# A change to a kernel

A Trainium2 kernel in raw Bass. Each change is traced through the code before it is run; then its result is given, and at the end why.

## The inputs

From the reference program:

~~~python
kernel_name = 'mk_seq_postln_d1_jaxref_r4_a0f94d'
_drawn_inputs = setup_inputs
def setup_inputs(seed: int=0):
    np.random.seed(seed)
    _w = jnp.asarray
    def _L0_attn_setup():
        import math
        import jax, jax.numpy as jnp
        import numpy as np
        D = 256
        NH = 16
        DH = D // NH
        def _rope(q, k, base=10000.0):
            half = q.shape[-1] // 2
            freqs = jnp.arange(half, dtype=q.dtype) / half
            theta = 1.0 / base ** freqs
            t = jnp.arange(q.shape[-2], dtype=q.dtype)
            ang = t[:, None] * theta[None, :]
            cos = jnp.cos(ang)[None, None, :, :]
            sin = jnp.sin(ang)[None, None, :, :]
            def rot(x):
                x1, x2 = (x[..., :half], x[..., half:])
                return jnp.concatenate([x1 * cos - x2 * sin, x1 * sin + x2 * cos], axis=-1)
            return (rot(q), rot(k))
        key = jax.random.key(seed)
        k1, k2, k3 = jax.random.split(key, 3)
        x = jax.random.normal(k1, (2, 512, D), dtype=jnp.float32)
        s = 1.0 / math.sqrt(D)
        W_qkv = jax.random.normal(k2, (D, 3 * D), dtype=jnp.float32) * s
        W_o = jax.random.normal(k3, (D, D), dtype=jnp.float32) * s
        return {'x': x, 'W_qkv': W_qkv, 'W_o': W_o}
    _L0_attn_in = _L0_attn_setup()
    def _L0_ffn_setup():
        import jax, jax.numpy as jnp
        import numpy as np
        IN_DIM = 256
        OUT_DIM = 256
        NUM_EXPERTS = 8
        TOP_K = 2
        key = jax.random.key(seed)
        ks = jax.random.split(key, 5)
        s = 1.0 / np.sqrt(IN_DIM)
        x = jax.random.normal(ks[0], (4, 512, IN_DIM), dtype=jnp.float32)
        Wg = jax.random.uniform(ks[1], (IN_DIM, NUM_EXPERTS), jnp.float32, -s, s)
        bg = jnp.zeros((NUM_EXPERTS,), jnp.float32)
        We = jax.random.uniform(ks[2], (NUM_EXPERTS, OUT_DIM, IN_DIM), jnp.float32, -s, s)
        be = jax.random.uniform(ks[3], (NUM_EXPERTS, OUT_DIM), jnp.float32, -s, s)
        return {'x': x, 'Wg': Wg, 'bg': bg, 'We': We, 'be': be}
    _L0_ffn_in = _L0_ffn_setup()
    _d = {'L0_attn_x': _L0_attn_in['x'], 'L0_attn_W_qkv': _L0_attn_in['W_qkv'], 'L0_attn_W_o': _L0_attn_in['W_o'], 'L0_ffn_Wg': _L0_ffn_in['Wg'], 'L0_ffn_bg': _L0_ffn_in['bg'], 'L0_ffn_We': _L0_ffn_in['We'], 'L0_ffn_be': _L0_ffn_in['be']}
    _x0 = _d['L0_attn_x']
    _d['L0_attn_x'] = jax.random.normal(jax.random.fold_in(jax.random.key(seed), 1), (16, 1024, 256), dtype=_x0.dtype)
    del _x0
    return _d
def setup_inputs(seed=0):
    import zlib
    import numpy as np
    out = dict(_drawn_inputs(seed))
    spreads = {'L0_ffn_bg': (0.0, 0.1)}
    factors = {}
    for name, (base, spread) in spreads.items():
        noise = np.random.default_rng([zlib.crc32(name.encode()), seed]).standard_normal(out[name].shape)
        drawn = base * np.exp(spread * noise) if base else spread * noise
        out[name] = jnp.asarray(drawn.astype(out[name].dtype))
    for name, factor in factors.items():
        out[name] = (out[name] * factor).astype(out[name].dtype)
    return out
~~~

## The kernel

This version passes the check below. Parts that the changes do not touch are left out, as marked.

~~~python
from contextlib import ExitStack
import numpy as np
import concourse.bass as bass
from concourse import mybir
F32 = mybir.dt.float32
F32R = mybir.dt.float32r
BF16 = mybir.dt.bfloat16
I32 = mybir.dt.int32
ALU = mybir.AluOpType
ACT = mybir.ActivationFunctionType
AX = mybir.AxisListType
P = 128
B, T, D = 16, 1024, 256
NH = 16
DH = D // NH
NE = 8
TILES = T // P
CH = 512
KT = D // P
QUAD = 4
SLOTS = NH // QUAD
ITEMS = 12
ITEM = [(kb, qc) for qc in range(T // CH) for kb in range(CH // P * (qc + 1))]
HALF = P // DH
TERMS = ((0, 0), (0, 1), (1, 0), (1, 1), (0, 2), (2, 0))
ROWS = len(TERMS) * DH
MROWS = ROWS + 3
VW = DH + 1
VQ = TILES * QUAD * VW + 32 - VW
EPS = 1e-5
FAR = -1e38
SENTINEL = 3e38
MAGIC = 0x5F3759DF
NB = 3
DMA = 16
BITEM = [(qt, kc) for kc in range(T // CH) for qt in range(CH // P * kc, TILES)]
LOADS = 2 * len(TERMS) * DMA
W_LOADS = 9
CONST_P, CONST_V = 5, 4
SWAP = [(i // DH) * DH + (i + DH // 2) % DH for i in range(32)]
# ... lines 41 to 46 stand in the diff
    ahead = seg in ("pre", "first", "mid")
    attend = seg in ("first", "mid", "last")
    behind = seg in ("mid", "last", "post")
    at = [[] for _ in range(SLOTS * ITEMS)]
# ... lines 51 to 93 stand in the diff
            if s + 1 < SLOTS:
                at[ITEMS * s + ITEMS + 1].append(("YT", s, 1))
# ... lines 96 to 151 stand in the diff
    for seg in ("mid", "pre"):
        steps = [s for s in plan(seg) if s[0] in BANKED]
        for n, step in enumerate(steps):
            out["pre" if seg == "pre" else "run", step] = n % NB
    return out
BANK = banks()
def bank(seg, step):
    return BANK["pre" if seg == "pre" else "run", step]
def ledger():
    book = {}
    def add(name, seg, step):
        book.setdefault((name, seg), []).append(step)
    for seg in SEGMENTS:
        for step in plan(seg):
# ... lines 166 to 171 left out
                add(f"stack{stack_of(seg, step)}", seg, step)
            if step[0] == "MT":
                add(f"maxrow{stack_of(seg, step)}", seg, step)
            if step[0] == "XL":
                add(f"x_loaded{step[1] % 2}", seg, step)
            for _ in range(LINKS.get(step[0], 0)):
# ... lines 178 to 183 stand in the diff
def stack_of(seg, step):
    kind, s = step[:2]
    if seg == "pre" or kind == "ST":
        return s
    return (s + {"LOAD": 3, "B": 2, "MT": 2}[kind]) % SLOTS
BOOK = ledger()
class Count:
    def __init__(self, seg, turn=None):
        self.seg, self.turn = seg, turn
    def from_start(self, name, offset, per=1):
        n = offset
        for seg in SEGMENTS[:SEGMENTS.index(self.seg)]:
            n += len(BOOK.get((name, seg), ())) * (NMID if seg == "mid" else 1)
        stride = len(BOOK.get((name, self.seg), ())) * per
        return self.turn * stride + n * per if self.seg == "mid" else n * per
    def at(self, name, step, per=1):
        here = BOOK[name, self.seg]
        return self.from_start(name, len(here) - here[::-1].index(step), per)
    def below(self, name, step, back=1, per=1):
        here = BOOK[name, self.seg]
        return self.from_start(name, here.index(step) + 1 - back, per)
    def so_far(self, name, step, per=1):
        n = 0
        for other in plan(self.seg):
            if other == step:
                break
            n += other in BOOK.get((name, self.seg), ())
        return self.from_start(name, n, per)
    def prev(self, name, step, per=1):
        before = SEGMENTS[:SEGMENTS.index(self.seg)]
# ... lines 214 to 224 left out
def attention_moe_kernel(nc, x, w_qkv, w_o, w_gate, b_gate, w_exp, b_exp, rot_cos, rot_sin, out):
# ... lines 226 to 228 left out
    with ExitStack() as ctx:
        def sb(name, shape, dt=F32):
            return ctx.enter_context(nc.sbuf_tensor(name, shape, dt))
# ... lines 232 to 237 left out
        wgate = sb("wgate_sb", [P, KT, NE])
        wgate_hi = sb("wgate_hi", [P, KT, P], F32R)
        wgate_lo = sb("wgate_lo", [P, KT, P], F32R)
        bgate = sb("bgate_sb", [P, 1])
        cos = sb("cos_sb", [P, T])
# ... lines 243 to 255 stand in the diff
        v_now = sb("v_now", [P, SLOTS, VQ])
        maxima = sb("maxima", [P, 2, QUAD * TILES])
        maxima_hi = sb("maxima_hi", [P, 2, QUAD * TILES // 2])
        maxrow = sb("maxrow", [QUAD * TILES, 3, P], BF16)
        maxrow_err = sb("maxrow_err", [QUAD * TILES, P])
        weights = sb("weights", [P, 2, QUAD, CH])
# ... lines 262 to 268 stand in the diff
        newton = sb("newton", [P, 8, 4])
        newton_i = sb("newton_i", [P, 2, 4], I32)
        zT_hi = sb("zT_hi", [P, KT, CH], F32R)
        zT_lo = sb("zT_lo", [P, KT, CH], F32R)
        narrow = sb("narrow", [P, CH + D])
# ... lines 274 to 280 left out
        gate_e = sb("gate_e", [P, 4, NE])
        picked = sb("picked", [P, 4, NE])
        chosen = sb("chosen", [P, 4, NE])
        gate_sum = sb("gate_sum", [P, 2, 4])
        gates = sb("gates", [P, 4, NE])
# ... lines 286 to 292 stand in the diff
        full = [sem(f"bank{i}_full") for i in range(NB)]
        free = [sem(f"bank{i}_free") for i in range(NB)]
        def v_heads(buf, s):
            return buf[:, s, 0:TILES * QUAD * VW].rearrange("p (b h v) -> p b h v", b=TILES, h=QUAD)
        def filled(eng, c, step):
            b = bank(c.seg, step)
            eng.wait_ge(full[b], c.at(f"bank{b}", step))
        def emptied(eng, c, step, prev=False):
# ... lines 301 to 318 left out
        def _(sp):
            for dst, src in ((wqkv[:, :, :], w_qkv.rearrange("(k p) n -> p k n", p=P)),
# ... lines 321 to 327 left out
                sp.dma_start(dst, src).then_inc(S["w_loaded"], DMA)
            def wait_all(*waits):
                for n, (name, value) in enumerate(waits):
                    sp.wait_ge(S[name], value)
                    if n + 1 < len(waits):
                        sp.sem_inc(S["sp_waits"], 1)
            def work(c, batch, kind, *a):
                step = (kind, *a)
                if kind == "XL":
                    (j,) = a
                    if j >= 2:
                        emptied(sp, c, ("XT", j - 2))
# ... lines 340 to 347 stand in the diff
                        waits += [(f"stack{n}", c.from_start(f"stack{n}", 0, LOADS)) for n in ((0, 1), (2,))[s]]
                        if s == 1:
# ... lines 350 to 356 stand in the diff
                    n = stack_of(c.seg, step)
                    if c.seg != "pre" and s == 0:
# ... lines 359 to 365 stand in the diff
                        waits.append(("scores_ready", c.from_start("scores_ready", 0)))
                    wait_all(*waits)
                    for t, parts_qk in enumerate(TERMS):
                        for which, stack in enumerate((q_stack, k_stack)):
                            src = scratch[which, parts_qk[which], QUAD * n:QUAD * (n + 1)]
                            sp.dma_start(stack[DH * t:DH * (t + 1), n, :, :], src.rearrange("h d t -> d h t")) \
                              .then_inc(S[f"stack{n}"], DMA)
                elif kind == "MT":
                    n = stack_of(c.seg, step)
                    sp.wait_ge(S["maxrows_ready"], c.at("maxrows_ready", step))
                    for part in range(3):
                        dst = q_stack[ROWS + part:ROWS + part + 1, n, :, :]
                        sp.dma_start(dst.rearrange("o h (t q) -> o (h t) q", q=P), maxrow[:, part, :]) \
                          .then_inc(S[f"maxrow{n}"], DMA)
                elif kind == "XR":
                    (g,) = a
                    sp.dma_start(z[:, g], x_d[batch - 1, :, 4 * g:4 * g + 4, :]).then_inc(S[f"resid_loaded{g}"], DMA)
                elif kind == "N2A":
                    (g,) = a
                    sp.wait_ge(S["normed"], c.at("normed", step))
                    sp.dma_start(out_d[batch - 1, :, 4 * g:4 * g + 4, :], z[:, g]).then_inc(S["stored"], DMA)
                elif kind == "END" and ("stored", c.seg) in BOOK:
                    sp.wait_ge(S["stored"], c.at("stored", ("N2A", 1), DMA))
                    sp.sem_inc(S["sp_waits"], 1)
            run(sp, work)
# ... lines 391 to 404 stand in the diff
            pool.wait_ge(S["w_loaded"], W_LOADS * DMA)
            pool.wait_ge(S["const_p"], CONST_P)
            def work(c, batch, kind, *a):
                step = (kind, *a)
                if kind == "ROPE":
                    s, k = a
                    x1, ch = rope[:, k % 2], k // 2
                    pool.wait_ge(S["swapped"], c.at("swapped", step))
                    pool.tensor_tensor(x1, x1, cos[:, ch * CH:(ch + 1) * CH], ALU.mult)
                    pool.tensor_tensor(rope_swap[:, :], rope_swap[:, :], sin[:, ch * CH:(ch + 1) * CH], ALU.mult) \
# ... lines 415 to 420 stand in the diff
                        if s < SLOTS - 1:
                            emptied(pool, c, ("VP", TILES // 2 - 1))
                        if c.seg != "pre":
                            pool.wait_ge(S["attended"], c.at("attended", ("PV", ITEMS * s + ITEMS - 1)))
                    pool.sem_inc(S["pool_waits"], 1)
                    pool.tensor_copy(v_heads(v_now, s), v_heads(v_next, s)).then_inc(S["values_copied"], 1)
            run(pool, work)
        @block.scalar
        def _(act):
            def work(c, batch, kind, *a):
                step = (kind, *a)
                b = bk[bank(c.seg, step)] if kind in BANKED else None
                fr = free[bank(c.seg, step)] if kind in BANKED else None
                if kind == "XT":
                    (j,) = a
                    filled(act, c, step)
                    act.activation(xT[:, :, 2 * P * j:2 * P * (j + 1)], b[:, :].rearrange("p (k n) -> p k n", k=KT),
                                   ACT.Copy).then_inc(fr, 1)
                elif kind == "QK":
# ... lines 440 to 447 stand in the diff
                    if j == 0 and c.seg == "pre":
                        act.wait_ge(S["const_p"], CONST_P)
                    if j == 0 and c.seg != "pre":
                        act.wait_ge(S["values_copied"], c.at("values_copied", ("VCOPY", SLOTS - 1)))
                    for tt in range(2):
                        kb = 2 * j + tt
                        dst = v_next[:, :, kb * QUAD * VW:(kb + 1) * QUAD * VW]
# ... lines 455 to 457 left out
                    last.then_inc(fr, 1)
                elif kind == "ST":
# ... lines 460 to 462 left out
                    if c.seg == "first" and n == 0 and p == 0:
                        act.wait_ge(S["w_split"], 1)
                    act.wait_ge(S["scores_ready"], c.at("scores_ready", step))
                    if p == 0:
                        if n >= 2:
                            act.wait_ge(S["attended"], c.at("attended", ("PV", n - 2)))
                        elif c.seg != "first":
                            act.wait_ge(S["attended"], c.from_start("attended", n))
                    act.activation(weights[:, n % 2, 2 * p:2 * p + 2, c0:CH], st[p][:, :, c0:CH], ACT.Exp,
                                   scale=DH ** -0.5).then_inc(S["weights_ready"], 1)
                elif kind == "YE":
                    s, qc = a
                    act.wait_ge(S["attended"], c.at("attended", ("PV", ITEMS * s + (3, ITEMS - 1)[qc])))
# ... lines 476 to 486 left out
                    act.activation(head_out[:, :], pv[:, :], ACT.Copy).then_inc(S["head_out_ready"], 1)
                elif kind == "HT":
                    g, kt = a
                    filled(act, c, step)
                    if g:
                        emptied(act, c, ("WO", 0, 1))
# ... lines 493 to 499 stand in the diff
                    last.then_inc(S["normed"], 1)
                elif kind == "ZT":
                    g, kt = a
                    filled(act, c, step)
                    if g:
                        emptied(act, c, ("MOE", 0, 3, NE // 2 - 1))
                    act.activation(zT_hi[:, kt], b[:, :], ACT.Copy).then_inc(S["hi_ready"], 1)
                elif kind == "GL":
                    filled(act, c, step)
                    act.activation(logitsT[:, :], b[0:NE, :], ACT.Identity, bias=bgate[0:NE, :]).then_inc(fr, 1)
# ... lines 510 to 512 left out
                elif kind == "GT":
# ... lines 514 to 517 left out
                    act.activation(gatesT[:, :], b[0:NE, :], ACT.Copy).then_inc(fr, 1)
            act.wait_ge(S["w_loaded"], W_LOADS * DMA)
            run(act, work)
        @block.vector
        def _(dve):
            linked = [0]
            def link(c, step, ins):
                if linked[0] is None or linked[1:] != [c.seg, step]:
                    linked[:] = [0, c.seg, step]
                linked[0] += 1
                ins.then_inc(S["link"], 1)
                here = BOOK["link", c.seg]
                dve.wait_ge(S["link"], c.from_start("link", here.index(step) + linked[0]))
            def hold():
                dve.sem_inc(S["dve_waits"], 1)
            dve.memset(q_stack[:, :, :, :], 0.0).then_inc(S["zeroed_v"], 1)
            dve.memset(k_stack[:, :, :, :], 0.0).then_inc(S["zeroed_v"], 1)
            dve.memset(wgate_hi[:, :, :].bitcast(F32), 0.0).then_inc(S["zeroed_v"], 1)
            dve.memset(wgate_lo[:, :, :].bitcast(F32), 0.0).then_inc(S["zeroed_v"], 1)
# ... lines 537 to 543 stand in the diff
            for kt in range(KT):
                w = weights[:, kt].rearrange("p a n -> p (a n)")
                dve.tensor_copy(wexp_hi[:, kt], w).then_inc(S["hi_split"], 1)
                dve.tensor_copy(wgate_hi[:, kt, 0:NE], wgate[:, kt]).then_inc(S["hi_split"], 1)
            dve.wait_ge(S["hi_split"], 2 * KT)
            for kt in range(KT):
                w = weights[:, kt].rearrange("p a n -> p (a n)")
                dve.tensor_tensor(wexp_lo[:, kt], w, wexp_hi[:, kt].bitcast(F32), ALU.subtract)
                last = dve.tensor_tensor(wgate_lo[:, kt, 0:NE], wgate[:, kt], wgate_hi[:, kt, 0:NE].bitcast(F32),
                                         ALU.subtract)
# ... lines 554 to 572 stand in the diff
                fr = free[bank(c.seg, step)] if kind in BANKED else None
                if kind == "B":
                    s, it, hh = a
                    qt, kc = BITEM[it]
                    w = min(CH, P * (qt + 1) - CH * kc)
# ... lines 578 to 591 stand in the diff
                        dve.wait_ge(S[f"maxrow{n}"], c.so_far(f"maxrow{n}", step, 3 * DMA))
                    src = b[0:QUAD * TILES, 0:P]
                    link(c, step, dve.tensor_copy(maxrow[:, 0], src))
                    dve.tensor_tensor(maxrow_err[:, :], src, maxrow[:, 0], ALU.subtract).then_inc(fr, 1)
                    emptied(dve, c, step)
                    link(c, step, dve.tensor_copy(maxrow[:, 1], maxrow_err[:, :]))
                    dve.tensor_tensor(maxrow[:, 2], maxrow_err[:, :], maxrow[:, 1], ALU.subtract) \
                        .then_inc(S["maxrows_ready"], 1)
                elif kind == "ROPE":
                    s, k = a
                    emptied(dve, c, ("QK", s, k))
                    if c.seg != "pre" or (s, k) > (0, 0):
# ... lines 604 to 619 stand in the diff
                    src = b[:, :].rearrange("p (t j r) -> p t j r", t=4, j=QUAD)
                    inv = sum_inv[:, :].rearrange("p (t j) -> p t j", t=4)
                    link(c, step, dve.reciprocal(inv, src[:, :, :, DH]))
                    if s == 0 and qc == 0 and c.seg != "first":
                        emptied(dve, c, ("HT", 1, 1))
                    dst = heads[:, 4 * qc:4 * qc + 4, s * QUAD * DH:(s + 1) * QUAD * DH]
                    dve.tensor_tensor(dst.rearrange("p t (j d) -> p t j d", j=QUAD), src[:, :, :, 0:DH],
                                      inv.unsqueeze(3).to_broadcast([P, 4, QUAD, DH]), ALU.mult).then_inc(fr, 1)
                elif kind == "WO":
                    g, tp = a
                    filled(dve, c, step)
                    if tp == 0:
                        dve.wait_ge(S[f"resid_loaded{g}"], c.at(f"resid_loaded{g}", ("XR", g), DMA))
                    zz = z[:, g, 2 * tp:2 * tp + 2]
                    dve.tensor_tensor(zz, b[:, :].rearrange("p (t d) -> p t d", t=2), zz, ALU.add).then_inc(fr, 1)
                    emptied(dve, c, step)
                    dve.bn_stats(stats[:, 2 * tp], z[:, g, 2 * tp])
                    link(c, step, dve.bn_stats(stats[:, 2 * tp + 1], z[:, g, 2 * tp + 1]))
# ... lines 638 to 648 stand in the diff
                    dve.tensor_tensor(zT_lo[:, kt], b[:, :], zT_hi[:, kt].bitcast(F32), ALU.subtract).then_inc(fr, 1)
                elif kind == "GLT":
                    filled(dve, c, step)
                    dve.tensor_copy(logits[:, :, 0:NE], b[:, 0:4 * NE].rearrange("p (t e) -> p t e", t=4)).then_inc(fr, 1)
                elif kind == "GA":
# ... lines 654 to 659 left out
                    dve.tensor_tensor(shift[:, :, :], logits[:, :, 0:NE], top[:, :, 0:1].to_broadcast([P, 4, NE]),
                                      ALU.subtract).then_inc(S["shifted"], 1)
# ... lines 662 to 666 left out
                elif kind == "GB":
                    link(c, step, dve.tensor_tensor(picked[:, :, :], left[:, :, 0:NE], logits[:, :, 0:NE], ALU.not_equal))
                    dve.wait_ge(S["gate_exp"], c.at("gate_exp", ("GA", a[0])))
# ... lines 670 to 675 left out
                elif kind == "BE":
                    g, tp = a
                    filled(dve, c, step)
                    zz = z[:, g, 2 * tp:2 * tp + 2]
                    dve.tensor_tensor(zz, b[:, :].rearrange("p (t d) -> p t d", t=2), zz, ALU.add).then_inc(fr, 1)
                elif kind == "MOE":
                    g, t, ch = a
# ... lines 683 to 685 left out
                    if t == 0 and ch == 0:
                        dve.wait_ge(S["gates_ready"], c.at("gates_ready", ("GB", g)))
                    link(c, step, dve.scalar_tensor_tensor(
                        out=acc, in0=b[:, 0:D], scalar=gates[:, t, 2 * ch:2 * ch + 1], in1=acc, op0=ALU.mult, op1=ALU.add))
                    dve.scalar_tensor_tensor(
                        out=acc, in0=b[:, D:2 * D], scalar=gates[:, t, 2 * ch + 1:2 * ch + 2], in1=acc,
                        op0=ALU.mult, op1=ALU.add).then_inc(fr, 1)
# ... lines 693 to 707 stand in the diff
            pe.wait_ge(S["w_split"], 1)
            pe.wait_ge(S["const_v"], CONST_V)
            def split_matmul(dst, lhs, rhs):
                pairs = [(i, j, kt) for i, j in ((0, 0), (0, 1), (1, 0)) for kt in range(KT)]
                for i, j, kt in pairs:
# ... lines 713 to 715 left out
            def work(c, batch, kind, *a):
                step = (kind, *a)
                if kind in BANKED:
                    nb = bank(c.seg, step)
                    b, fu = bk[nb], full[nb]
                def room():
                    if c.seg != "pre" or BOOK[f"bank{nb}", "pre"].index(step) > 0:
                        pe.wait_ge(free[nb], c.below(f"bank{nb}", step, 1))
                if kind == "XT":
                    (j,) = a
                    pe.wait_ge(S[f"x_loaded{j % 2}"], c.at(f"x_loaded{j % 2}", ("XL", j), DMA))
# ... lines 727 to 732 left out
                elif kind == "QK":
                    s, k = a
                    which, ch = k % 2, k // 2
# ... lines 736 to 741 left out
                    last.then_inc(fu, 1)
                elif kind == "VP":
# ... lines 744 to 750 left out
                    last.then_inc(fu, 1)
                elif kind == "B":
                    s, it, hh = a
                    n = stack_of(c.seg, step)
                    qt, kc = BITEM[it]
                    w = min(CH, P * (qt + 1) - CH * kc)
# ... lines 757 to 771 stand in the diff
                    n, p = a
                    s, it = divmod(n, ITEMS)
                    kb, qc = ITEM[it]
                    c0 = score_width(kb, qc)
                    if it == 0 and p == 0:
                        pe.wait_ge(S[f"maxrow{s}"], c.so_far(f"maxrow{s}", step, 3 * DMA))
                    if c.seg != "first" or n > 0:
                        pe.wait_ge(S["weights_ready"], c.below("weights_ready", step, 2))
                    diagonal = kb * P >= qc * CH
                    for i in range(2):
                        hh = 2 * p + i
# ... lines 783 to 787 left out
                elif kind == "PV":
                    (n,) = a
                    s, it = divmod(n, ITEMS)
                    kb, qc = ITEM[it]
                    c0 = score_width(kb, qc)
                    if it == 0:
                        pe.wait_ge(S["values_copied"], c.so_far("values_copied", step))
# ... lines 795 to 814 left out
                elif kind == "HT":
                    g, kt = a
# ... lines 817 to 821 left out
                elif kind == "WO":
                    g, tp = a
# ... lines 824 to 831 left out
                elif kind == "ZT":
                    g, kt = a
# ... lines 834 to 860 left out
                elif kind == "BE":
                    g, tp = a
# ... lines 863 to 869 left out
                elif kind == "MOE":
                    g, t, ch = a
# ... lines 872 to 875 left out
def rotation_tables():
    half = DH // 2
# ... lines 878 to 901 left out
~~~

## The check

Each version is built for the chip and then run in the instruction-level simulator with its race detector on. The run must end, and the outputs must be finite and agree with the reference within bounds. A version can fail by a data race, a semaphore race, a deadlock, NaN or inf, wrong values, a read of memory that it has not written, or a refusal by the build. The simulator fills memory that was never written with NaN and refuses most reads of bytes that still belong to an earlier tile. The race detector takes semaphore waits and drains, with what follows from them, as order. Queue order serves between TensorE's matmuls and transposes, except in the row-tile case below; on another engine it does not order a compute instruction's write after an earlier compute instruction's read, whatever the distance. It also counts as data races, when nothing orders them, two engines on one PSUM bank and 32-partition quadrant, reads included; two matmuls from different row tiles of one tiling mode into one bank and quadrant; and two Pool instructions in which different Q7 cores both read or both write the same 16 partitions, the cores being counted from each operand's start partition. A wait on an engine's compute instruction covers its earlier compute instructions. Most reads of SBUF or PSUM bytes last written under another tensor's name are refused, padding included.

## Change 1, to the kernel above

~~~diff
--- before.py
+++ after.py
@@ -41,6 +41,9 @@
 LAST_B = ("B", SLOTS - 1, ITEMS - 1, QUAD - 1)
 def score_width(kb, qc):
     return max(0, kb * P - qc * CH)
+PE_WORK = {"XT": 2, "QK": 8, "VP": 8, "ST": 2, "PV": 4, "YT": 2, "HT": 2, "WO": 8, "ZT": 2, "GL": 6, "GLT": 1,
+           "GT": 2, "BE": 4, "MOE": 6, "MT": 1}
+RSTD_STEPS = 13
 SEGMENTS = ("pre", "first", "mid", "last", "post")
 NMID = B - 2
 def plan(seg):
@@ -51,43 +54,52 @@
     if ahead and seg != "pre":
         at[0] += [("XL", 0), ("XL", 1)]
         at[1] += [("XT", 0), ("XL", 2), ("XT", 1), ("XL", 3)]
-        at[2] += [("XT", 2), ("XT", 3)]
+        at[2] += [("XT", 2)]
+        at[3] += [("XT", 3)]
         for s in range(NH // HALF):
             for k in range(4):
-                n = 3 + 14 * s + 2 * k
+                n = (3, 27)[s] + 2 * k
                 at[n].append(("QK", s, k))
                 at[n + 1].append(("ROPE", s, k))
-                at[n + 3].append(("SPLIT", s, k))
+                at[n + 2].append(("CAST", s, k, 0))
+                at[n + 3].append(("CAST", s, k, 1))
         for j in range(TILES // 2):
-            at[12 + j].append(("VP", j))
+            at[15 + 3 * j].append(("VP", j))
         for s in range(SLOTS - 1):
-            at[(18, 26, 38)[s]].append(("VCOPY", s))
+            at[(25, 26, 38)[s]].append(("VCOPY", s))
     if attend:
         at[2].append(("VCOPY", SLOTS - 1))
     if behind:
         at[1].append(("YT", SLOTS - 1, 1))
-        for g, (moe0, moe1) in enumerate(((13, 27), (34, 44))):
-            o = 3 + 2 * g
-            at[0].append(("XR", g))
-            at[o - 1] += [("HT", g, kt) for kt in range(KT)]
-            at[o] += [("WO", g, tp) for tp in range(2)]
-            at[o + 1].append(("N1", g))
-            at[o + 2].append(("N1A", g))
-            o3 = (6, 28)[g]
-            at[o3] += [("ZT", g, kt) for kt in range(KT)]
-            at[o3 + 1].append(("GL", g))
-            at[o3 + 2].append(("GLT", g))
-            at[o3 + 3].append(("GA", g))
-            at[o3 + 4].append(("GB", g))
-            at[o3 + 5].append(("GT", g))
-            at[o3 + 5] += [("BE", g, tp) for tp in range(2)] if g else []
-            if not g:
-                at[o3 + 6] += [("BE", g, tp) for tp in range(2)]
+        for g in range(2):
+            at[2].append(("XR", g))
+            for kt in range(KT):
+                at[3 + 2 * g].append(("HT", g, kt))
+            for tp in range(2):
+                at[(4, 6)[g] + tp].append(("WO", g, tp))
+            first = (6, 9)[g]
+            for i in range(RSTD_STEPS):
+                at[first + i // 5].append(("RS", 1, g, i))
+            at[first + 3].append(("N1A", g))
+            gate = (10, 29)[g]
+            at[gate] += [("ZT", g, kt) for kt in range(KT)]
+            at[gate + 1] += [("GL", g)]
+            at[gate + 2] += [("GLT", g), ("GA", g)]
+            at[gate + 3] += [("GB", g), ("GT", g)]
+            at[gate + 4] += [("BE", g, tp) for tp in range(2)]
+            moe0, moe1 = ((14, 29), (33, 46))[g]
             jobs = [("MOE", g, t, c) for t in range(4) for c in range(NE // 2)]
             for n, job in enumerate(jobs):
                 at[moe0 + n * (moe1 - moe0) // len(jobs)].append(job)
-            at[moe1 + 1].append(("N2", g))
-            at[moe1 + 2].append(("N2A", g))
+            second = (29, 46)[g]
+            if g == 0:
+                at[second].append(("N2", g))
+                for i in range(RSTD_STEPS):
+                    at[second + 1 + i // 5].append(("RS", 2, g, i))
+                at[second + 4].append(("N2A", g))
+            else:
+                at[second] += [("N2", g), *(("RS", 2, g, i) for i in range(5))]
+                at[second + 1] += [*(("RS", 2, g, i) for i in range(5, RSTD_STEPS)), ("N2A", g)]
     if attend:
         for s in range(SLOTS):
             at[ITEMS * s + 6].append(("YT", s, 0))
@@ -96,56 +108,62 @@
     bslots = {"pre": (), "first": (0, 1, 2, 3), "mid": (0, 1, 2, 3), "last": (0, 1), "post": ()}[seg]
     for s in bslots:
         if s < SLOTS - 1:
+            at[ITEMS * s + ITEMS].append(("MC", s))
             at[ITEMS * s + ITEMS + 1].append(("MT", s))
     if seg == "mid" or seg == "last":
+        at[0].append(("MC", SLOTS - 1))
         at[1].append(("MT", SLOTS - 1))
     out = []
     if seg == "pre":
         out += [("XL", 0), ("XL", 1), ("XT", 0), ("XL", 2), ("XT", 1), ("XL", 3), ("XT", 2), ("XT", 3)]
+        jobs = []
         for s in range(NH // HALF):
+            jobs += [("VP", 2 * s + j) for j in range(2)]
             for k in range(4):
-                out += [("QK", s, k), ("ROPE", s, k), ("SPLIT", s, k)]
+                jobs += [("QK", s, k), ("ROPE", s, k), ("CAST", s, k, 0), ("CAST", s, k, 1)]
             if s == 0:
-                out += [("LOAD", 0), ("LOAD", 1)]
-        out += [("VP", j) for j in range(TILES // 2)] + [("VCOPY", s) for s in range(SLOTS - 1)]
+                jobs += [("LOAD", 0), ("LOAD", 1)]
+        out += jobs
+        out += [("VCOPY", s) for s in range(SLOTS - 1)]
         out += [("LOAD", 2)]
         for s in range(2):
             out += [("B", s, it, hh) for it in range(ITEMS) for hh in range(QUAD)]
-            out += [("MT", s)]
+            out += [("MC", s), ("MT", s)]
         return out
     for n in range(SLOTS * ITEMS):
         s, it = divmod(n, ITEMS)
+        row = []
         if attend:
             if it == 2 and (ahead or s == 0):
-                out.append(("LOAD", s))
-            out.append(("ST", n, 0))
-            bj = [("B", s, it, hh) for hh in range(QUAD)] if s in bslots else []
-            out += bj[:2]
-            out.append(("ST", n, 1))
-        ex = at[n]
-        half = (len(ex) + 1) // 2
-        out += ex[:half]
-        if attend:
-            out += bj[2:]
-        out += ex[half:]
+                row.append(("LOAD", s))
+            row += [("ST", n, 0), ("ST", n, 1)]
+        row += at[n]
         if attend and n:
-            out += [("PV", n - 1)]
+            row += [("PV", n - 1)]
             if (n - 1) % ITEMS in (3, ITEMS - 1):
-                out.append(("YE", (n - 1) // ITEMS, int((n - 1) % ITEMS != 3)))
+                row.append(("YE", (n - 1) // ITEMS, int((n - 1) % ITEMS != 3)))
         if n == 0 and behind:
-            out += [("PV", SLOTS * ITEMS - 1), ("YE", SLOTS - 1, 1)]
+            row += [("PV", SLOTS * ITEMS - 1), ("YE", SLOTS - 1, 1)]
+        marks = [PE_WORK.get(step[0], 0) for step in row]
+        total, done, nb = sum(marks), 0, 0
+        for step, mark in zip(row, marks):
+            out.append(step)
+            done += mark
+            while attend and s in bslots and nb < QUAD and done * QUAD >= (nb + 0.7) * total:
+                out.append(("B", s, it, nb))
+                nb += 1
     return out
 BANKED = ("XT", "QK", "VP", "YT", "HT", "WO", "ZT", "GL", "GLT", "GT", "BE", "MOE", "B", "MT")
 COUNTED = {
     "scores_ready": ("ST",), "weights_ready": ("ST",), "attended": ("PV",), "head_out_ready": ("YE",),
-    "swapped": ("ROPE",), "rotated": ("ROPE",), "parts_ready": ("SPLIT",), "parts_stored": ("SPLIT",),
-    "values_copied": ("VCOPY",), "maxima_ready": ("MT",), "maxrows_ready": ("MT",),
-    "stats_ready": ("N1", "N2"), "normed": ("N1A", "N2A"), "hi_ready": ("ZT",),
+    "swapped": ("ROPE",), "rotated": ("ROPE",), "cast": ("CAST",),
+    "values_copied": ("VCOPY",), "maxima_ready": ("MC",), "maxrows_ready": ("MT",),
+    "summed": ("N2",), "root": ("RS",), "normed": ("N1A", "N2A"), "hi_ready": ("ZT",),
     "shifted": ("GA",), "gate_exp": ("GA",), "gates_ready": ("GB",),
     "stored": ("N2A",),
 }
 LINKS = {
-    "SPLIT": 3, "YT": 1, "WO": 2, "N1": 12, "N2": 14, "MT": 2, "GA": 3, "GB": 4, "MOE": 1,
+    "YT": 1, "WO": 2, "N2": 1, "MT": 2, "GA": 3, "GB": 4, "MOE": 1,
 }
 def banks():
     out = {}
@@ -178,6 +196,11 @@
                 add("link", seg, step)
             if step[0] == "XR":
                 add(f"resid_loaded{step[1]}", seg, step)
+            if step[0] == "CAST" and not step[3]:
+                add("rest_ready", seg, step)
+            if step[0] == "CAST" and step[3]:
+                add("parts_ready", seg, step)
+                add("parts_stored", seg, step)
             if step[0] == "ROPE":
                 add("turning", seg, step)
     return book
@@ -243,13 +266,13 @@
         sin = sb("sin_sb", [P, T])
         ident = sb("ident", [P, P])
         ident_bf = sb("ident_bf", [P, P], BF16)
-        far_qk = sb("far_qk", [P, P], BF16)
+        far_q = sb("far_q", [P, CH])
         far_kq = sb("far_kq", [P, P], BF16)
         x_in = sb("x_in", [P, 2, 2, D])
         xT = sb("xT", [P, KT, T])
         rope = sb("rope", [P, 2, CH])
         rope_swap = sb("rope_swap", [P, CH])
-        parts = sb("parts", [P, 3, CH], BF16)
+        parts = sb("parts", [P, 2, 3, CH], BF16)
         q_stack = sb("q_stack", [P, SLOTS, QUAD, T], BF16)
         k_stack = sb("k_stack", [P, SLOTS, QUAD, T], BF16)
         v_next = sb("v_next", [P, SLOTS, VQ])
@@ -262,7 +285,7 @@
         head_out = sb("head_out", [P, CH])
         sum_inv = sb("sum_inv", [P, 4 * QUAD])
         heads = sb("heads", [P, TILES, D])
-        headsT = sb("headsT", [P, KT, CH])
+        headsT = x_in.rearrange("p a t d -> p a (t d)")
         z = sb("z", [P, 2, 4, D])
         stats = sb("stats", [P, 4, 6])
         moments = sb("moments", [P, 2, 4, 2])
@@ -286,7 +309,7 @@
         st = [ctx.enter_context(nc.psum_tensor(f"scores{i}", [P, 2, CH], F32)) for i in range(2)]
         pv = ctx.enter_context(nc.psum_tensor("attend", [P, CH], F32))
         bk = [ctx.enter_context(nc.psum_tensor(f"bank{i}", [P, CH], F32)) for i in range(NB)]
-        names = [*COUNTED, "link", "turning", "sp_waits", "pool_waits", "dve_waits", "zeroed", "zeroed_v", "const_v", "const_p", "w_loaded", "hi_split", "w_split"]
+        names = [*COUNTED, "link", "rest_ready", "parts_ready", "parts_stored", "turning", "sp_waits", "pool_waits", "dve_waits", "zeroed", "zeroed_v", "const_v", "const_p", "w_loaded", "hi_split", "w_split"]
         names += [f"{n}{i}" for n in ("stack", "maxrow") for i in range(SLOTS)]
         names += [f"{n}{i}" for n in ("x_loaded", "resid_loaded") for i in range(2)]
         S = {n: sem(n) for n in names}
@@ -340,8 +363,8 @@
                     nxt = batch if c.seg == "pre" else batch + 1
                     sp.dma_start(x_in[:, j % 2], x_d[nxt, :, 2 * j:2 * j + 2, :]) \
                       .then_inc(S[f"x_loaded{j % 2}"], DMA)
-                elif kind == "SPLIT":
-                    s, k = a
+                elif kind == "CAST" and a[2]:
+                    s, k, _ = a
                     which, ch = k % 2, k // 2
                     waits = [("parts_ready", c.at("parts_ready", step))]
                     if c.seg != "pre" and k == 0:
@@ -350,7 +373,7 @@
                             waits.append(("stack3", c.at("stack3", ("LOAD", 0), LOADS)))
                     wait_all(*waits)
                     dst = scratch[which].rearrange("a h d t -> (h d) a t")
-                    sp.dma_start(dst[s * P:(s + 1) * P, :, ch * CH:(ch + 1) * CH], parts[:, :, :]) \
+                    sp.dma_start(dst[s * P:(s + 1) * P, :, ch * CH:(ch + 1) * CH], parts[:, k % 2]) \
                       .then_inc(S["parts_stored"], DMA)
                 elif kind == "LOAD":
                     (s,) = a
@@ -359,7 +382,7 @@
                         waits = [("parts_stored", c.from_start("parts_stored", 0, DMA))]
                     else:
                         half = ((0, 0, 1) if c.seg == "pre" else (None, 0, 0, 1))[s]
-                        waits = [("parts_stored", c.at("parts_stored", ("SPLIT", half, 3), DMA))]
+                        waits = [("parts_stored", c.at("parts_stored", ("CAST", half, 3, 1), DMA))]
                     if c.seg != "pre" and s > 0:
                         waits.append(("scores_ready", c.at("scores_ready", ("ST", ITEMS * s - 1, 1))))
                     elif c.seg in ("mid", "last"):
@@ -391,14 +414,14 @@
         @block.gpsimd
         def _(pool):
             pool.memset(ident[:, :], 0.0).then_inc(S["zeroed"], 1)
-            pool.memset(far_qk[:, :], 0.0).then_inc(S["zeroed"], 1)
+            pool.memset(far_q[:, :], 0.0).then_inc(S["zeroed"], 1)
             pool.memset(far_kq[:, :], 0.0).then_inc(S["zeroed"], 1)
             pool.memset(v_next[:, :, :], 1.0).then_inc(S["const_p"], 1)
             pool.memset(v_now[:, :, :], 1.0).then_inc(S["const_p"], 1)
             pool.wait_ge(S["zeroed"], 3)
             pool.affine_select(out=ident[:, :], in_=ident[:, :], compare_op=ALU.not_equal, fill=1.0, base=0,
                                pattern=[[-1, P]], channel_multiplier=1).then_inc(S["const_p"], 1)
-            pool.affine_select(out=far_qk[:, :], in_=far_qk[:, :], compare_op=ALU.is_ge, fill=FAR, base=0,
+            pool.affine_select(out=far_q[:, CH - P:], in_=far_q[:, CH - P:], compare_op=ALU.is_ge, fill=FAR, base=0,
                                pattern=[[-1, P]], channel_multiplier=1).then_inc(S["const_p"], 1)
             pool.affine_select(out=far_kq[:, :], in_=far_kq[:, :], compare_op=ALU.is_ge, fill=FAR, base=0,
                                pattern=[[1, P]], channel_multiplier=-1).then_inc(S["const_p"], 1)
@@ -415,6 +438,15 @@
                         .then_inc(S["turning"], 1)
                     pool.wait_ge(S["turning"], c.at("turning", step))
                     pool.tensor_tensor(x1, x1, rope_swap[:, :], ALU.add).then_inc(S["rotated"], 1)
+                elif kind == "CAST":
+                    s, k, n = a
+                    x1 = rope[:, k % 2]
+                    pool.wait_ge(S["cast"], c.at("cast", step))
+                    if n == 0:
+                        pool.tensor_tensor(x1, x1, parts[:, k % 2, 0], ALU.subtract).then_inc(S["rest_ready"], 1)
+                    else:
+                        pool.tensor_tensor(parts[:, k % 2, 2], x1, parts[:, k % 2, 1], ALU.subtract) \
+                            .then_inc(S["parts_ready"], 1)
                 elif kind == "VCOPY":
                     (s,) = a
                     if c.seg != "first" or s < SLOTS - 1:
@@ -440,8 +472,17 @@
                     s, k = a
                     filled(act, c, step)
                     if c.seg != "pre" or (s, k) > (0, 1):
-                        act.wait_ge(S["parts_ready"], c.below("parts_ready", ("SPLIT", s, k), 2))
+                        act.wait_ge(S["parts_ready"], c.below("parts_ready", ("CAST", s, k, 1), 2))
                     act.activation(rope[:, k % 2], b[:, :], ACT.Copy).then_inc(fr, 1)
+                elif kind == "CAST":
+                    s, k, n = a
+                    if n:
+                        act.wait_ge(S["rest_ready"], c.at("rest_ready", ("CAST", s, k, 0)))
+                    else:
+                        act.wait_ge(S["rotated"], c.at("rotated", ("ROPE", s, k)))
+                        if c.seg != "pre" or (s, k) > (0, 1):
+                            act.wait_ge(S["parts_stored"], c.below("parts_stored", ("CAST", s, k, 1), 2, DMA))
+                    act.activation(parts[:, k % 2, n], rope[:, k % 2], ACT.Copy).then_inc(S["cast"], 1)
                 elif kind == "VP":
                     (j,) = a
                     filled(act, c, step)
@@ -493,7 +534,7 @@
                     act.activation(headsT[:, kt], b[:, :], ACT.Copy).then_inc(fr, 1)
                 elif kind in ("N1A", "N2A"):
                     (g,) = a
-                    act.wait_ge(S["stats_ready"], c.at("stats_ready", (kind[:2], g)))
+                    act.wait_ge(S["root"], c.at("root", ("RS", int(kind[1]), g, RSTD_STEPS - 1)))
                     for t in range(4):
                         last = act.activation(z[:, g, t], z[:, g, t], ACT.Identity, bias=newton[:, 7, t:t + 1],
                                               scale=newton[:, 6, t:t + 1])
@@ -537,7 +578,7 @@
             dve.memset(logits[:, :, NE:], SENTINEL).then_inc(S["const_v"], 1)
             dve.memset(taken[:, :, :], SENTINEL).then_inc(S["const_v"], 1)
             dve.wait_ge(S["zeroed_v"], 4)
-            dve.memset(k_stack[ROWS:MROWS, :, :, :], 1.0).then_inc(S["const_v"], 1)
+            dve.memset(k_stack[ROWS:MROWS, :, :, :], -1.0).then_inc(S["const_v"], 1)
             dve.wait_ge(S["const_p"], CONST_P)
             dve.tensor_copy(ident_bf[:, :], ident[:, :]).then_inc(S["const_v"], 1)
             dve.wait_ge(S["w_loaded"], W_LOADS * DMA)
@@ -554,19 +595,24 @@
             last.then_inc(S["w_split"], 1)
             dve.wait_ge(S["w_split"], 1)
             dve.wait_ge(S["const_v"], CONST_V)
-            def rstd(c, step, g):
-                v, y, t, u = newton[:, 0], newton[:, 1], newton[:, 2], newton[:, 3]
-                link(c, step, dve.tensor_scalar(v, moments[:, g, :, 1], EPS, None, ALU.add))
-                link(c, step, dve.tensor_scalar(newton_i[:, 0], v.bitcast(I32), 1, None, ALU.logical_shift_right))
-                link(c, step, dve.tensor_scalar(y.bitcast(I32), newton_i[:, 0], -1.0, float(MAGIC), ALU.mult, ALU.add))
-                for n in range(3):
-                    link(c, step, dve.scalar_tensor_tensor(out=t, in0=y, scalar=-0.5, in1=y, op0=ALU.mult, op1=ALU.mult))
-                    link(c, step, dve.tensor_tensor(u, t, v, ALU.mult))
-                    dst = newton[:, 6] if n == 2 else newton[:, 4 + n]
-                    link(c, step, dve.scalar_tensor_tensor(out=dst, in0=u, scalar=1.5, in1=y, op0=ALU.add, op1=ALU.mult))
-                    y = dst
-                dve.scalar_tensor_tensor(out=newton[:, 7], in0=moments[:, g, :, 0], scalar=-1.0, in1=newton[:, 6],
-                                         op0=ALU.mult, op1=ALU.mult).then_inc(S["stats_ready"], 1)
+            def rstd_step(g, i):
+                v, t, u = newton[:, 0], newton[:, 2], newton[:, 3]
+                ys = [newton[:, 1], newton[:, 4], newton[:, 5], newton[:, 6]]
+                if i == 0:
+                    return dve.tensor_scalar(v, moments[:, g, :, 1], EPS, None, ALU.add)
+                if i == 1:
+                    return dve.tensor_scalar(newton_i[:, 0], v.bitcast(I32), 1, None, ALU.logical_shift_right)
+                if i == 2:
+                    return dve.tensor_scalar(ys[0].bitcast(I32), newton_i[:, 0], -1.0, float(MAGIC), ALU.mult, ALU.add)
+                if i == RSTD_STEPS - 1:
+                    return dve.scalar_tensor_tensor(out=newton[:, 7], in0=moments[:, g, :, 0], scalar=-1.0, in1=ys[3],
+                                                    op0=ALU.mult, op1=ALU.mult)
+                n, part = divmod(i - 3, 3)
+                if part == 0:
+                    return dve.scalar_tensor_tensor(out=t, in0=ys[n], scalar=-0.5, in1=ys[n], op0=ALU.mult, op1=ALU.mult)
+                if part == 1:
+                    return dve.tensor_tensor(u, t, v, ALU.mult)
+                return dve.scalar_tensor_tensor(out=ys[n + 1], in0=u, scalar=1.5, in1=ys[n], op0=ALU.add, op1=ALU.mult)
             def work(c, batch, kind, *a):
                 step = (kind, *a)
                 b = bk[bank(c.seg, step)] if kind in BANKED else None
@@ -578,14 +624,21 @@
                     filled(dve, c, step)
                     dst = (maxima[:, s % 2, hh * TILES + qt:hh * TILES + qt + 1] if kc == 0 else
                            maxima_hi[:, s % 2, hh * 4 + qt - 4:hh * 4 + qt - 3])
-                    dve.tensor_reduce(dst, b[:, 0:w], AX.X, ALU.max, negate=True).then_inc(fr, 1)
-                elif kind == "MT":
+                    if qt // 4 == kc:
+                        hold()
+                        dve.tensor_tensor_reduce(out=b[:, 0:w], in0=b[:, 0:w], in1=far_q[:, CH - w:CH], scale=1.0,
+                                                 scalar=-SENTINEL, op0=ALU.add, op1=ALU.max, accum_out=dst).then_inc(fr, 1)
+                    else:
+                        dve.tensor_reduce(dst, b[:, 0:w], AX.X, ALU.max).then_inc(fr, 1)
+                elif kind == "MC":
                     (s,) = a
                     last_b = ("B", s, ITEMS - 1, QUAD - 1)
                     emptied(dve, c, last_b, prev=s == SLOTS - 1 and c.seg != "pre")
                     m = maxima[:, s % 2].rearrange("p (h t) -> p h t", h=QUAD)[:, :, 4:TILES]
-                    dve.tensor_tensor(m, m, maxima_hi[:, s % 2].rearrange("p (h t) -> p h t", h=QUAD), ALU.min) \
+                    dve.tensor_tensor(m, m, maxima_hi[:, s % 2].rearrange("p (h t) -> p h t", h=QUAD), ALU.max) \
                         .then_inc(S["maxima_ready"], 1)
+                elif kind == "MT":
+                    (s,) = a
                     filled(dve, c, step)
                     n = (stack_of(c.seg, step) - 1) % SLOTS
                     if c.seg != "pre" or s > 0:
@@ -604,16 +657,6 @@
                         dve.wait_ge(S["rotated"], c.below("rotated", step, 1))
                     hold()
                     dve.stream_shuffle(rope_swap[:, :], rope[:, k % 2], SWAP).then_inc(S["swapped"], 1)
-                elif kind == "SPLIT":
-                    s, k = a
-                    x1 = rope[:, k % 2]
-                    dve.wait_ge(S["rotated"], c.at("rotated", ("ROPE", s, k)))
-                    if c.seg != "pre" or (s, k) > (0, 0):
-                        dve.wait_ge(S["parts_stored"], c.below("parts_stored", step, 1, DMA))
-                    link(c, step, dve.tensor_copy(parts[:, 0], x1))
-                    link(c, step, dve.tensor_tensor(x1, x1, parts[:, 0], ALU.subtract))
-                    link(c, step, dve.tensor_copy(parts[:, 1], x1))
-                    dve.tensor_tensor(parts[:, 2], x1, parts[:, 1], ALU.subtract).then_inc(S["parts_ready"], 1)
                 elif kind == "YT":
                     s, qc = a
                     filled(dve, c, step)
@@ -638,11 +681,15 @@
                     hold()
                     dve.bn_aggr(moments[:, g, 2 * tp], stats[:, 2 * tp])
                     link(c, step, dve.bn_aggr(moments[:, g, 2 * tp + 1], stats[:, 2 * tp + 1]))
-                elif kind == "N1":
-                    (g,) = a
-                    if g:
-                        dve.wait_ge(S["normed"], c.at("normed", ("N1A", 0)))
-                    rstd(c, step, g)
+                elif kind == "RS":
+                    which, g, i = a
+                    if i:
+                        dve.wait_ge(S["root"], c.below("root", step, 1))
+                    elif which == 2:
+                        dve.wait_ge(S["summed"], c.at("summed", ("N2", g)))
+                    if i == 0 and (which, g) != (1, 0):
+                        dve.wait_ge(S["normed"], c.so_far("normed", step))
+                    rstd_step(g, i).then_inc(S["root"], 1)
                 elif kind == "ZT":
                     g, kt = a
                     dve.wait_ge(S["hi_ready"], c.at("hi_ready", step))
@@ -693,15 +740,13 @@
                 elif kind == "N2":
                     (g,) = a
                     emptied(dve, c, ("MOE", g, 3, NE // 2 - 1))
-                    dve.wait_ge(S["normed"], c.below("normed", ("N2A", g), 1))
                     for t in range(3):
                         dve.bn_stats(stats[:, t], z[:, g, t])
                     link(c, step, dve.bn_stats(stats[:, 3], z[:, g, 3]))
                     hold()
                     for t in range(3):
                         dve.bn_aggr(moments[:, g, t], stats[:, t])
-                    link(c, step, dve.bn_aggr(moments[:, g, 3], stats[:, 3]))
-                    rstd(c, step, g)
+                    dve.bn_aggr(moments[:, g, 3], stats[:, 3]).then_inc(S["summed"], 1)
             run(dve, work)
         @block.tensor
         def _(pe):
@@ -757,15 +802,11 @@
                     if it == 0 and hh == 0:
                         pe.wait_ge(S[f"stack{n}"], c.so_far(f"stack{n}", step, LOADS))
                     room()
-                    diagonal = qt // 4 == kc
-                    last = pe.matmul(b[:, 0:w], q_stack[0:ROWS, n, hh, qt * P:(qt + 1) * P],
-                                     k_stack[0:ROWS, n, hh, kc * CH:kc * CH + w], start=True, stop=not diagonal)
-                    if diagonal:
-                        last = pe.matmul(b[:, w - P:w], ident_bf[:, :], far_qk[:, :], start=False, stop=True)
-                    last.then_inc(fu, 1)
+                    pe.matmul(b[:, 0:w], q_stack[0:ROWS, n, hh, qt * P:(qt + 1) * P],
+                              k_stack[0:ROWS, n, hh, kc * CH:kc * CH + w], start=True, stop=True).then_inc(fu, 1)
                 elif kind == "MT":
                     (s,) = a
-                    pe.wait_ge(S["maxima_ready"], c.at("maxima_ready", step))
+                    pe.wait_ge(S["maxima_ready"], c.at("maxima_ready", ("MC", s)))
                     room()
                     pe.transpose(b[0:QUAD * TILES, 0:P], maxima[:, s % 2, :], ident[:, :]).then_inc(fu, 1)
                 elif kind == "ST":
~~~

### Trace

**Step 1. Hunks in order.**
- Constants `PE_WORK` and `RSTD_STEPS = 13` are added.
- `plan`: SPLIT becomes `CAST 0/1`. N1 and the square-root half of N2 become thirteen `RS` steps. `MC` is cut out of MT. B steps are spread over a row by PE work. XT, QK, VP, VCOPY, XR, HT, WO, gating, MOE and N2 move to new rows.
- `COUNTED`, `LINKS` and `ledger`: `cast`, `rest_ready`, `summed` and `root` arrive. `parts_ready` and `parts_stored` now count CAST 1.
- Buffers: `far_q` [P, 512] replaces `far_qk`, `parts` gains two slots, and `headsT` becomes a view of `x_in`.
- SP: the store reads `parts[:, k % 2]`, and LOAD waits on the CAST store.
- Pool and ACT: CAST work is added, and the QK wait and the N1A/N2A wait are renamed.
- DVE: the `k_stack` rows become -1, `rstd_step` appears, B uses `tensor_tensor_reduce`, MC is new, and N2 is shortened.
- PE: B loses its mask matmul, and MT waits on MC.

**Step 2. `headsT = x_in.rearrange(...)`.** Does ACT's HT write hit bytes that XT still reads? In a mid turn XL 0 to 3 sit in rows 0 and 1, XT 2 in row 2, and XT 3 first in row 3. HT(0, kt) is appended to row 3 after XT 3 and QK. ACT does `filled(act, c, step)` for HT, and that PE increment covers PE's earlier XT 3, so the write is ordered. In the other direction, XL 0 of the next turn overwrites what WO read. XL with j < 2 has no wait of its own. SP, however, has passed `sp.wait_ge(S["normed"], c.at("normed", step))` for N2A 1 in row 47, and that value descends from RS, MOE and WO(1, 1). The view is covered in both directions, under the one name `x_in`.

**Step 3. Mask and sign.** For qt = 5, kc = 1, w = 256. `far_q[:, 256:512]` holds 128 zero columns and then the triangle. Columns 384 to 511 are filled by the `affine_select` after the memset wait, and DVE has waited for `const_p`. `tensor_tensor_reduce` has one PSUM input and one SBUF input, and it writes fp32 to PSUM. Maxima are now positive, MC combines with `ALU.max`, and the `k_stack` rows are -1, so the subtraction keeps its sign.

**Step 4. MC and MT.** Last B of s = 0 is in row 11, MC 0 in row 12, MT 0 in row 13. MC waits `emptied(dve, c, last_b, ...)`, and PE waits `maxima_ready` at `("MC", s)`. MC 3 is in row 0 of the following segment, before B of s = 1 reuses `maxima[:, 1]` in row 12. In each row the test `done * QUAD >= (nb + 0.7) * total` ends at 4 >= 3.7, so all four B steps are emitted.

**Step 5. RS chain.** `below("root", step, 1)` is the number of RS steps before this one, so each step waits for its predecessor. RS(1, 1, 0) in row 9 comes after N1A 0 in that row, and `so_far("normed")` adds 1. RS(2, 1, 0) adds 3. RS(1, 0, 0) has no `normed` wait, yet newton rows 6 and 7 were read by N2A 1 of the previous turn. WO has waited `resid_loaded0`, whose DMA SP issued after its `normed` wait, so that order is inherited. N2 lost its `normed` wait; the RS that follows carries it, and `summed` orders the aggregates. N2 calls `link` once, as its entry in LINKS says.

**Step 6. Reordered VP in `pre`.** VP 0 now precedes every QK. Is `xT` ready? The banks run XT 0, 1, 2, 3 on 0, 1, 2, 0, then VP 0 on 1 and VP 1 on 2. If the left-out lines call `room()` as usual, VP 0 waits for XT 1's release, and VP 1 for XT 2's. ACT's earlier copies are covered. The VP lines are not printed, so only this much can be said. VCOPY 0 in row 25 follows VP 3 in row 24.

**Step 7. CAST data path.** ACT writes `parts[:, k % 2, 0]` and increments `cast`. Pool subtracts into `rope` and increments `rest_ready`. ACT writes part 1, Pool writes part 2 and increments `parts_ready`, and SP stores. Both `rope` passes on Pool are separated through ACT. QK(s, k) waits `parts_ready` two back, which frees `rope[:, k % 2]`. Data through the engines is ordered.

**Step 8. `parts_stored`.** Reuse of a slot rests on `act.wait_ge(S["parts_stored"], c.below("parts_stored", ("CAST", s, k, 1), 2, DMA))`. The removed SPLIT used back = 1. How many stores can be in flight now?
- In `pre`, CAST(0,0,0) and CAST(0,1,0) wait for no store. Store 0 is issued after `parts_ready` 1, and store 1 after `parts_ready` 2.
- SP's only waits before a store are `parts_ready` and, outside `pre` with k = 0, stack counts. Nothing makes store 1 wait for store 0 to land.
- CAST(0,2,0): index 2, 2 + 1 - 2 = 1, so the wait is `parts_stored >= 16`. Both stores add 16 to that semaphore in pieces.

Could FIFO order on the SP queue close this? The DMA page of the Trainium skill says that a DMA's increments come from up to 16 engines finishing independently, that completion is not FIFO per issuing engine, and that two DMAs in flight on one semaphore can fill each other's count. Ten increments from store 0 and six from store 1 meet 16 while store 0 is still reading `parts[:, 0]`. ACT would then overwrite that slot.

**Step 9. Does another wait hide it?** For k = 2, QK(0,2) waits `parts_ready >= 1`, an engine count and not a store completion. The LOAD waits of 64 and 128 take the whole total and come later. In mid turns the same holds: CAST(0,2,0) in row 9 asks for turn base + 16, with stores 0 and 1 issued in rows 6 and 8 and no completion wait between them. `x_loaded` and `resid_loaded` are split by slot (`j % 2`, `g`), whereas `parts_stored` stays one semaphore for two slots. The suspicion stands.

**Step 10. Remaining.** MOE for g = 0 ends in row 28 and N2 0 is in row 29; for g = 1 they are rows 45 and 46. Buffer growth is 2048 + 3072 - 4096 - 256 = 768 bytes, with the total not printed. LOAD 1 in row 14 follows CAST(0,3,1) in row 12, and LOAD 3 in row 38 follows row 36. No cycle shows.

**Step 11. Weighing.** The one fault found is the two-back wait on a shared DMA semaphore. It appears already in `pre`, in the static order of increments and on every schedule, and a race detector meets it as a wait that different increments can satisfy. The overwrite of `parts` under store 0 is its consequence and comes after the wait. The forecast is a semaphore race at `parts_stored`, the doubt being whether the detector treats one queue's stores as ordered.

Verdict before the run: it fails with a semaphore race (chance of passing: 20 in 100).

### Result

The version failed with a semaphore race.

~~~text
SemaphoreRace: Activation (I-870) waits for semaphore $121 parts_stored >= 16, which can be met by SP (I-68) (incremented it to 16) and also by SP (I-70) (incremented it to 32): on hardware the wait may pass after either.
~~~

## Trying a fix

Step 8 found this fault. The message's I-68 and I-70 are the stores of CAST(0,0,1) and CAST(0,1,1), and `parts_stored >= 16` is ACT's wait in CAST(0,2,0). Each slot of `parts` needs its own store semaphore, waited one store back, and LOAD must wait on both.

~~~diff
--- before.py
+++ after.py
@@ -201,5 +201,5 @@
             if step[0] == "CAST" and step[3]:
                 add("parts_ready", seg, step)
-                add("parts_stored", seg, step)
+                add(f"parts_stored{step[2] % 2}", seg, step)
             if step[0] == "ROPE":
                 add("turning", seg, step)
@@ -310,7 +310,7 @@
         pv = ctx.enter_context(nc.psum_tensor("attend", [P, CH], F32))
         bk = [ctx.enter_context(nc.psum_tensor(f"bank{i}", [P, CH], F32)) for i in range(NB)]
-        names = [*COUNTED, "link", "rest_ready", "parts_ready", "parts_stored", "turning", "sp_waits", "pool_waits", "dve_waits", "zeroed", "zeroed_v", "const_v", "const_p", "w_loaded", "hi_split", "w_split"]
+        names = [*COUNTED, "link", "rest_ready", "parts_ready", "turning", "sp_waits", "pool_waits", "dve_waits", "zeroed", "zeroed_v", "const_v", "const_p", "w_loaded", "hi_split", "w_split"]
         names += [f"{n}{i}" for n in ("stack", "maxrow") for i in range(SLOTS)]
-        names += [f"{n}{i}" for n in ("x_loaded", "resid_loaded") for i in range(2)]
+        names += [f"{n}{i}" for n in ("x_loaded", "resid_loaded", "parts_stored") for i in range(2)]
         S = {n: sem(n) for n in names}
         full = [sem(f"bank{i}_full") for i in range(NB)]
@@ -375,13 +375,14 @@
                     dst = scratch[which].rearrange("a h d t -> (h d) a t")
                     sp.dma_start(dst[s * P:(s + 1) * P, :, ch * CH:(ch + 1) * CH], parts[:, k % 2]) \
-                      .then_inc(S["parts_stored"], DMA)
+                      .then_inc(S[f"parts_stored{k % 2}"], DMA)
                 elif kind == "LOAD":
                     (s,) = a
                     n = stack_of(c.seg, step)
                     if c.seg != "pre" and s == 0:
-                        waits = [("parts_stored", c.from_start("parts_stored", 0, DMA))]
+                        waits = [(f"parts_stored{i}", c.from_start(f"parts_stored{i}", 0, DMA)) for i in range(2)]
                     else:
                         half = ((0, 0, 1) if c.seg == "pre" else (None, 0, 0, 1))[s]
-                        waits = [("parts_stored", c.at("parts_stored", ("CAST", half, 3, 1), DMA))]
+                        waits = [(f"parts_stored{i}", c.at(f"parts_stored{i}", ("CAST", half, 2 + i, 1), DMA))
+                                 for i in range(2)]
                     if c.seg != "pre" and s > 0:
                         waits.append(("scores_ready", c.at("scores_ready", ("ST", ITEMS * s - 1, 1))))
@@ -482,5 +483,6 @@
                         act.wait_ge(S["rotated"], c.at("rotated", ("ROPE", s, k)))
                         if c.seg != "pre" or (s, k) > (0, 1):
-                            act.wait_ge(S["parts_stored"], c.below("parts_stored", ("CAST", s, k, 1), 2, DMA))
+                            stored = f"parts_stored{k % 2}"
+                            act.wait_ge(S[stored], c.below(stored, ("CAST", s, k, 1), 1, DMA))
                     act.activation(parts[:, k % 2, n], rope[:, k % 2], ACT.Copy).then_inc(S["cast"], 1)
                 elif kind == "VP":
~~~

Store k + 2 needs `parts_ready` from CAST(s, k + 2, 1), which follows ACT's wait for store k, so no later increment can fill that wait. LOAD asks both semaphores for exactly the stores issued, and SP issues later ones after it. New risks are one more semaphore, a further wait per LOAD, and a left-out line that names `parts_stored`. A second fault in the reordered plan, hidden by the early stop, is the larger doubt. Chance of passing: 80 in 100.

The patched version passed the check.

The run confirms that the message is gone and that no second fault shows in the simulator; the patched version was not run on a chip. The patch cures the fault and keeps what the change gained, since store k + 1 may still overlap store k; it costs one more semaphore and one more wait in each LOAD. "Each slot of `parts` needs its own store semaphore" is too strong: the single `parts_stored` waited one store back would also be safe, without that overlap.

## Why change 1 failed

The rule is on the Trainium skill's DMA page: while two DMAs in flight share a semaphore, a count below their whole total does not tell whose increments filled it. Before the change SPLIT waited `c.below("parts_stored", step, 1, DMA)`, the total of all stores issued so far. By the same page a chip could be harmed: ACT could overwrite `parts[:, 0]` while its store still reads it.

The trace in hindsight. Step 8 decided it: it computed the threshold, found no completion wait between the two stores, and refused queue order as an answer. Step 9 rightly excluded the `parts_ready` wait of QK(0,2) and the LOAD totals, and saw that `x_loaded` and `resid_loaded` are already split by slot, the form that the patched version gives `parts_stored`.

Step 6 rests in part on left-out VP lines, as it says. Step 3's "Maxima are now positive" is false as written: the maxima are stored without negation, and a maximum of scores can itself be negative; its conclusion about the -1 rows stands. The result settles the doubt left in step 11: the checker does not take the increments of two SP stores in flight on one semaphore as ordered.

To carry over. When a DMA source buffer goes from one slot to two and the reuse wait from one store back to two, check whether both stores can be in flight on one semaphore. If so the count does not name the slot: give each slot its own semaphore, or wait for the total of all stores issued.
